# A change to a kernel

A Trainium2 kernel in raw Bass. Each change is traced through the code before it is run; then its result is given, and at the end why.

## The inputs

From the reference program:

~~~python
kernel_name = 'mk_gps_d2_gnn_r16_dc8b11'
~~~

The reference program's inputs, by name, type and shape:

~~~text
x: float32 [6250, 256]
src: int32 [106250]
dst: int32 [106250]
edge_attr_4: float32 [106250, 4]
edge_attr_8: float32 [106250, 8]
node_vec1: float32 [6250, 1]
L0_gnn_W: float32 [256, 256]
L0_gnn_att_src: float32 [4, 64]
L0_gnn_att_dst: float32 [4, 64]
L0_gnn_bias: float32 [256]
L0_mix_w_qkv: float32 [256, 768]
L0_mix_b_qkv: float32 [768]
L0_mix_kln_g: float32 [32]
L0_mix_kln_b: float32 [32]
L0_mix_vln_g: float32 [32]
L0_mix_vln_b: float32 [32]
L0_mix_w1: float32 [256, 256]
L0_mix_b1: float32 [256]
L0_mix_w2: float32 [256, 256]
L0_mix_b2: float32 [256]
L0_ffn_Wr: float32 [256, 8]
L0_ffn_br: float32 [8]
L0_ffn_W1: float32 [8, 256, 512]
L0_ffn_b1: float32 [8, 512]
L0_ffn_W2: float32 [8, 512, 256]
L0_ffn_b2: float32 [8, 256]
L0_ffn_gamma: float32 [256]
L0_ffn_beta: float32 [256]
L1_gnn_sc_w0: float32 [64, 64]
L1_gnn_sc_w1: float32 [64, 64]
L1_gnn_lin1_w0: float32 [64, 64]
L1_gnn_lin1_w1: float32 [64, 64]
L1_gnn_fc_w1: float32 [8, 64]
L1_gnn_fc_w2: float32 [64, 256]
L1_gnn_lin2_w00: float32 [64, 64]
L1_gnn_lin2_w01: float32 [64, 64]
L1_gnn_lin2_w10: float32 [64, 64]
L1_gnn_lin2_w11: float32 [64, 64]
L1_mix_Wqkv: float32 [1536, 256]
L1_mix_Wout: float32 [256, 512]
L1_mix_bout: float32 [256]
L1_ffn_attention_mask: float32 [8, 1, 1, 256]
L1_ffn_wr: float32 [256, 1]
L1_ffn_br: float32 [1]
L1_ffn_w1: float32 [256, 1024]
L1_ffn_b1: float32 [1024]
L1_ffn_w2: float32 [1024, 256]
L1_ffn_b2: float32 [256]
~~~

## The kernel

This version passes the check below. Parts that the changes do not touch are left out, as marked.

~~~python
from contextlib import ExitStack, contextmanager
import concourse.bass as bass
from concourse import mybir
F32 = mybir.dt.float32
I32 = mybir.dt.int32
BF16 = mybir.dt.bfloat16
U32 = mybir.dt.uint32
U16 = mybir.dt.uint16
ALU = mybir.AluOpType
ACT = mybir.ActivationFunctionType
AX = mybir.AxisListType
N = 6250
# ... lines 13 to 18 left out
P = 128
GT = 5
GE = P * GT
FULL = E // GE
GROUPS = FULL + 1
TAIL = (E - FULL * GE) // GT
ETILES = GROUPS * GT
SLOTS = 6
# ... lines 27 to 34 left out
T1 = SUB * ST
GE1 = P * T1
FULL1 = E // GE1
GROUPS1 = FULL1 + 1
REPEATED = GROUPS1 * GE1 - E
QB1 = -(-GROUPS1 // NB)
SLOTS1 = QB1 * NB
PER = 5
LAST = PER * CHUNKS
# ... lines 44 to 72 left out
def blocks(eng, body):
    for u in range(SLOTS):
        body(u, u, u, u, None)
    with eng.Fori(1, CHUNKS + 1) as k:
        for r in range(SLOTS):
            body(k * SLOTS + r, r, SLOTS, SLOTS * CHUNKS + SLOTS - 1, k)
    for u in range(SLOTS * (CHUNKS + 1), GROUPS):
        body(u, u % SLOTS, u, u, None)
def turns(eng, body):
    m = 2 * PER
    for g in range(m):
        body(g, g, g, g, g // PER)
    with eng.Fori(1, LAST // m) as k:
        for r in range(m):
            body(k * m + r, r, m, LAST // m * m - 1, k * 2 + r // PER)
    for g in range(LAST // m * m, GROUPS1):
        body(g, g % m, g, g, g // PER)
def hold(eng, sem, value):
    eng.wait_ge(sem, value)
    eng.nop(nofuse=True)
# ... lines 93 to 114 left out
def front0(env, acc, den, iota, adst_all):
    nc, a, sem, ident, ones, stats = (env[k] for k in ("nc", "a", "sem", "ident", "ones", "stats"))
    srcI, dstRel, baseI, spanI, iotaI = (env[k] for k in ("srcI", "dstRel", "baseI", "spanI", "iotaI"))
# ... lines 118 to 120 left out
    with ExitStack() as ctx:
        sb = lambda n, s, d=F32: ctx.enter_context(nc.sbuf_tensor("f0_" + n, s, d))
# ... lines 123 to 133 left out
        st = sb("st", [QB, NB, GE], I32)
        stf = sb("stf", [QB, NB, GE])
        dstI = sb("dst_i", [P, ETILES], I32)
        tailM = sb("tail_m", [1, TAIL * GT], I32)
        tailF = sb("tail_f", [1, TAIL * GT])
        gm, gmt = sb("gm", [QB, NB, 2]), sb("gmt", [1, 2])
        grow, sp_ = sb("grow", [1, GROUPS]), sb("sp", [1, GROUPS])
# ... lines 141 to 144 left out
        s_w, s_dst, s_src, s_mm, s_row, s_dp, s_tb, s_zp = (
# ... lines 146 to 152 left out
        with nc.Block() as block:
            @block.sync
            def _(sp):
# ... lines 156 to 167 left out
                def store(u, s):
                    sp.wait_ge(s_xnT, u + 1)
                    sp.dma_start(env["xnT_d"][0][:, :, bass.ds(u * CH, CH)], xnT[:, s, :, :]).then_inc(s_sx[s], 16)
                    sp.wait_ge(s_hrow, 2 * u + 2)
                    rows_dma(sp, tab_v[u], hrow[:, s, :, :], s_st[s])
                def store_dst(n, u0, m):
                    sp.wait_ge(s_dp, n)
                    rows_dma(sp, dst_v[:, bass.ds(u0, m), :],
                             parts[:, 0:2 * m, :, :].rearrange("p (u t) i c -> p u (t i c)", t=2), s_tb)
                def step(u, s, lo, hi):
# ... lines 178 to 182 left out
                    elif lo == 9:
# ... lines 184 to 186 left out
                    if lo == 5:
                        sp.wait_ge(s_c, 1)
                        turned("src", srcI, s_src)
# ... lines 190 to 205 left out
            def _(pool):
# ... lines 207 to 209 left out
                nc.gpsimd.memset(srcI[:, FULL * GT:ETILES], 0)
# ... lines 211 to 231 left out
            def _(v):
# ... lines 233 to 260 left out
                def relative():
                    nc.vector.tensor_copy(dstT[:, 0:FULL * GT], dstI[:, 0:FULL * GT])
                    nc.vector.tensor_copy(dstT[0:TAIL, FULL * GT:ETILES], dstI[0:TAIL, FULL * GT:ETILES])
                    v.wait_ge(s_row, 1)
                    nc.vector.tensor_copy(grow[:, :], pR[0:1, 0:GROUPS])
                    nc.vector.tensor_copy(baseI[:, 0:GROUPS], pR[0:1, 0:GROUPS])
                    v.drain()
                    nc.vector.tensor_tensor(out=sp_[:, :], in0=pR[0:1, GROUPS:2 * GROUPS], in1=grow[:, :], op=ALU.subtract)
                    v.drain()
                    nc.vector.tensor_reduce(spanI[:, :], sp_[:, :], AX.X, ALU.max)
                    nc.vector.tensor_tensor(out=dstRel[:, 0:ETILES].rearrange("p (g j) -> p g j", j=GT),
                                            in0=dstT[:, :].rearrange("p (g j) -> p g j", j=GT),
                                            in1=pR[:, 0:GROUPS].unsqueeze(2).broadcast_to([P, GROUPS, GT]), op=ALU.subtract)
                def finish(u, s):
# ... lines 275 to 278 left out
                    nc.vector.tensor_copy(stats[:, bass.ds(u * 2, 2), :], rn[:, s, :, :])
                def split(t0, n, stored):
                    if stored is not None:
                        v.wait_ge(s_tb, stored)
                    left = adst_all[:, bass.ds(t0, n), H0:2 * H0]
# ... lines 284 to 314 left out
            def _(act):
# ... lines 316 to 327 left out
                def turn(u, s, lo):
# ... lines 329 to 331 left out
                    nc.scalar.copy(xnT[:, s, :, :], pT[:, s % 2, 0:2 * CH].rearrange("p (k n) -> p k n", k=2))\
                      .then_inc(s_xnT, 1)
                def rows(u, s, lo):
                    if lo >= 4:
                        hold(act, s_st[s], (u // 4) * 32)
                    for t in range(2):
                        hold(act, s_h, 2 * u + t + 1)
                        nc.scalar.copy(hrow[:, s, t, :], pH[0:R, t, 0:TAB0])
                        nc.scalar.copy(adst_all[:, bass.ds(2 * u + t, 1), :], pH[0:R, t:t + 1, C:C + 8]).then_inc(s_hrow, 1)
# ... lines 341 to 353 left out
            def _(pe):
# ... lines 355 to 372 left out
                def ranges():
                    pe.wait_ge(s_mm, 1)
                    for i in range(2):
                        to = pR[:, GROUPS * i:GROUPS * i + GROUPS]
                        nc.tensor.matmul(to[:, 0:FULL], ones[0:QB, :], gdiag[:, i, :, :].rearrange("q b n -> q (b n)"),
                                         start=True, stop=True)
                        last = nc.tensor.matmul(to[:, FULL:GROUPS], ones[0:1, :], gmt[:, i:i + 1], start=True, stop=True)
                    last.then_inc(s_row, 1)
# ... lines 381 to 404 left out
                nc.gpsimd.inc_swdge_sem(dma_sems, [16 * groups] * len(dma_sems), mode="sub")
                clear(pool, sems)
def one_hots(nc, env, iota, out, g):
    return nc.vector.tensor_tensor(
        out=out, in0=iota.unsqueeze(1).broadcast_to([P, GT, W]),
        in1=env["dstRel"][:, bass.ds(g * GT, GT)].unsqueeze(2).broadcast_to([P, GT, W]), op=ALU.is_equal)
def component_columns(t, k, h):
    n = 2 * k + h
    return t[:, 0:64] if n == 0 else t[:, 63 + n:252 + n + 1:3]
def edges0(env, acc, den, pI, adst_all):
    nc, a, sem, ident, ones = (env[k] for k in ("nc", "a", "sem", "ident", "ones"))
    srcI, baseI, g0, g0b = env["srcI"], env["baseI"], env["g0"], env["g0b"]
    pself = env["pself"]
    HD = 32
    LATE = SLOTS * (CHUNKS + 1)
    KEYS = [LATE + i for i in (2, 3, 6, 7, 8, 9)]
    with ExitStack() as ctx:
        sb = lambda n, s, d=F32: ctx.enter_context(nc.sbuf_tensor("e0_" + n, s, d))
        pb = lambda n, s: ctx.enter_context(nc.psum_tensor("e0_" + n, s, F32))
        ix = sb("ix", [P, SLOTS, GT], I32)
        rows = sb("rows", [P, SLOTS, GT, TAB0])
        dw = sb("dw", [W, SLOTS, 3 * H0], BF16)
        oh = sb("oh", [P, SLOTS, GT, W])
        ohT = sb("ohT", [W, 2, GT, P], BF16)
        ee = sb("ee", [P, 6, GT, H0])
        lg = sb("lg", [P, GT, H0])
        p = sb("p", [P, 3, GT, D0])
        ohp = sb("ohp", [P, 3, GT, H0, W])
        wkv = env["wkv0"][:, :].rearrange("p (k n) -> p k n", k=3)
        xk = sb("xk", [128, 2, CH])
        sq = sb("sq", [R, 2 * C])
        kvb = sb("kvb", [R, 2 * C])
        ss, sd, ri = (sb(n, [R, 2, 16]) for n in ("ss", "sd", "ri"))
        kvn = sb("kvn", [R, 2, 4, 129])
        epst = sb("epst", [128, 1])
        pT = pb("pT", [128, 1024])
        pE = pb("pE", [P, 512])
        pU = pb("pU", [128, 2, 512])
        pKV, pS = pb("pKV", [128, 512]), pb("pS", [128, 512])
        iota = pI[:, 0:W]
        eq = pI[:, W:W + GT * W].rearrange("p (j n) -> p j n", n=W)
        s_row = env["s_rows"][0:GT]
        s_dw = [sem(f"e0_dw{i}") for i in range(SLOTS)]
        s_ix, s_oh, s_T, s_ohT, s_E, s_lg, s_ed, s_p, s_ohp, s_acc, s_add = (
            sem("e0_" + n) for n in ("ix", "oh", "T", "ohT", "E", "logits", "exponents", "p", "weighted", "acc", "added"))
# ... lines 450 to 465 left out
        wqT = env["wkv0"][:, 0:2 * C].rearrange("p (g n) -> p g n", g=2)
        wq = env["wkv0"][:, 2 * C:4 * C].rearrange("p (k n) -> p k n", k=2)
        m1 = wqkv[:, 0, 0:2 * C].rearrange("p (g n) -> p g n", g=2)
        kdiag, dcol = (wqkv[:, 1, C * i:C * i + C].rearrange("p (g n) -> p g n", g=2) for i in range(2))
        sA, kvT = (wqkv[:, 2, C * i:C * i + C].rearrange("p (g n) -> p g n", g=2) for i in range(2))
        s_fw = sem("fold_weights")
        s_f = {k: sem("fold_" + k) for k in ("wq", "qt", "qtc", "kd", "d", "dc", "kvT", "m", "mc", "g", "gc")}
        blank = sb("blank", [8 * T1, T1 // 2 * P])
        s_blank, s_zd, s_ew, s_kw, s_wo, s_t1, s_tc1 = (
            sem("ahead_" + n) for n in ("blank", "zeros", "weights", "key_weights", "out_weights", "turned", "copied"))
        s_td1 = [sem(f"ahead_stored{i}") for i in range(2)]
        s_am, s_amT, s_am1, s_amr, s_amrc, s_amb, s_gb = (
            sem("tab_" + n) for n in ("max", "T", "max1", "row", "row_copied", "broadcast", "self"))
        def one_pass():
            with nc.Block() as block:
                @block.gpsimd
                def _(pool):
                    def step(g, s, lo, hi, k):
                        if lo < SLOTS:
                            at = srcI[:, g * GT:(g + 1) * GT]
                        else:
                            at = ix[:, s, :]
                            hold(pool, s_ix, g - SLOTS + 1)
# ... lines 489 to 498 stand in the diff
                              .then_inc(s_row[j], 16)
                    blocks(pool, step)
                @block.sync
                def _(sp):
                    def tables():
                        sp.dma_start(wqkv[:, 0:2, :], a["L0_mix_w_qkv"].rearrange("(k p) n -> p k n", p=128))\
                          .then_inc(s_qw, 16)
                        sp.dma_start(wqkv[:, 2, :], a["L0_mix_b_qkv"].rearrange("(o n) -> o n", o=1)
                                     .broadcast_to([128, 3 * C])).then_inc(s_qw, 16)
                    def turned_ahead():
                        for b in range(2):
                            sp.dma_start(wk1[:, b, :].rearrange("p (i k) -> p i k", i=4),
                                         a["L1_mix_Wqkv"].rearrange("(i p) k -> p i k", p=128)[:, 4 + 4 * b:8 + 4 * b, :])\
                              .then_inc(s_kw, 16)
                    def blanks():
# ... lines 514 to 530 left out
                    def edge_mlp():
                        sp.wait_ge(s_zd, 16)
                        for j in range(T1):
# ... lines 534 to 558 left out
                    def ahead(lo, hi):
                        if lo == SLOTS - 1:
# ... lines 561 to 570 left out
                        if lo == GROUPS - 1:
                            for i in range(2):
                                sp.wait_ge(s_td1[i], 48)
                            output_inputs()
                            sp.wait_ge(s_ew, 16 * (T1 + 8 + 7))
                    def step(g, s, lo, hi, k):
                        if lo == 1:
                            tables()
                        base = sp.value_load(baseI[0:1, bass.ds(g, 1)], min_val=0, max_val=N)
                        if lo >= SLOTS:
                            sp.wait_ge(s_E, g - SLOTS + 1)
                        sp.dma_start(dw[:, s, :], env["dst_tab"][bass.ds(base, W), :]).then_inc(s_dw[s], 16)
                        ahead(lo, hi)
                        if k is not None and s == 0:
                            sp.wait_ge(s_kv, 2 * k)
                            sp.dma_start(xk[:, :, :], env["xnT_d"][0][:, :, bass.ds((k - 1) * CH, CH)]).then_inc(s_xk, 16)
                    blocks(sp, step)
                @block.scalar
                def _(act):
                    def stage(g, s, lo):
                        if lo >= SLOTS:
                            hold(act, s_acc, g - SLOTS + 1)
                            nc.scalar.copy(ix[:, s, :], srcI[:, bass.ds(g * GT, GT)]).then_inc(s_ix, 1)
                    def turn(g, s, lo):
                        if lo >= 2:
                            hold(act, s_E, g - 1)
                        hold(act, s_T, g + 1)
                        nc.scalar.copy(ohT[:, s % 2, :, :],
                                       pT[0:W, 0:P * GT].rearrange("p (j e) -> p j e", e=P))\
                          .then_inc(s_ohT, 1)
                    def store_turned(n):
                        b, k = n // 2, n % 2
                        to = (env["wkv1_d"][:, k, 512 * b:512 * b + 512] if n < 4 else
                              env["woT1_d"][:, 2 * k:2 * k + 2, :].rearrange("p k c -> p (k c)"))
                        act.wait_ge(s_tc1, n + 1)
                        act.dma_start(to, turned1[:, n % 2, :]).then_inc(s_td1[n % 2], 16)
                        if n == 1:
                            act.dma_start(wk1[:, 0, :].rearrange("p (k f) -> p k f", k=2),
                                          a["L1_mix_Wout"].rearrange("(k p) f -> p k f", p=128)).then_inc(s_wo, 16)
                    def step(g, s, lo, hi, k):
                        if lo == hi and lo - 1 in KEYS:
                            store_turned(KEYS.index(lo - 1))
                        if lo == 0:
                            for i in range(2):
                                turn(i, i, i)
                            act.wait_ge(s_gb, 1)
                            nc.scalar.activation(pself[:, :, :], g_[:, :, :], ACT.Exp)
                        if hi <= GROUPS - 3:
                            turn(g + 2, (s + 2) % SLOTS, lo + 2)
                        if k is not None and s in (0, 3):
                            act.wait_ge(s_kvb, 1)
                            hold(act, s_kvn, 2 * k + s // 3)
                            nc.scalar.copy(pKV[0:R, :], kvb[:, :]).then_inc(s_pb, 1)
                        if lo >= 3:
                            hold(act, s_acc, g - 2)
                        hold(act, s_ed, g + 1)
                        nc.scalar.activation(p[:, s % 3, :, 0:H0], ee[:, 4 + s % 2, :, :], ACT.Exp).then_inc(s_p, 1)
                        if hi <= GROUPS - 4:
                            stage(g + 3, (s + 3) % SLOTS, lo + 3)
                        if k is not None and s in (1, 4):
                            hold(act, s_kv, 2 * k + 1 + s // 4)
                            nc.scalar.activation(sq[:, :], pKV[0:R, :], ACT.Square).then_inc(s_sq, 1)
                        if k is not None and s in (2, 5):
                            t = s // 5
                            hold(act, s_ss, 2 * k - 1 + t)
                            nc.scalar.activation(sd[:, t, :], ss[:, t, :], ACT.Sqrt, bias=epst[0:R, :], scale=1.0 / HD)\
                              .then_inc(s_sd, 1)
                        if lo == SLOTS - 1:
                            act.wait_ge(s_bp, 1)
                            nc.scalar.copy(kvb[:, :], pKV[0:R, :]).then_inc(s_kvb, 1)
                    blocks(act, step)
                @block.vector
                def _(v):
                    def bounds():
                        nc.vector.tensor_reduce(amax[:, :], adst_all[:, :, 0:H0].rearrange("p t c -> p c t"), AX.X, ALU.max)\
                          .then_inc(s_am, 1)
                        hots(0, 0, 0)
                        v.wait_ge(s_amT, 1)
# ... lines 649 to 687 left out
                    def hots(g, s, lo):
                        if lo >= SLOTS:
                            v.wait_ge(s_acc, g - SLOTS + 1)
                        one_hots(nc, env, iota, oh[:, s, :, :], g).then_inc(s_oh, 1)
                    def add(g, s):
                        base = v.value_load(baseI[0:1, bass.ds(g, 1)], min_val=0, max_val=N)
                        v.wait_ge(s_acc, g + 1)
                        for q in range(2):
                            w = acc[D0 * q:D0 * (q + 1), :, bass.ds(base, W)]
                            part = pU[D0 * q:D0 * (q + 1), s % 2, 0:4 * W].rearrange("p (k h n) -> p k h n", k=2, h=2)
                            nc.vector.tensor_tensor(out=w, in0=w, in1=part[:, :, q, :], op=ALU.add)
                        w = den[:, bass.ds(base, W)]
                        nc.vector.tensor_tensor(out=w, in0=w, in1=pU[0:H0, s % 2, 4 * W:5 * W], op=ALU.add).then_inc(s_add, 1)
                    def exponents(g, s, lo):
                        for j in range(GT):
                            v.wait_ge(s_row[j], 16 * (g + 1))
# ... lines 704 to 779 left out
                    def step(g, s, lo, hi, k):
# ... lines 781 to 790 left out
                        if hi <= GROUPS - 3:
                            hots(g + 2, (s + 2) % SLOTS, lo + 2)
# ... lines 793 to 799 left out
                        if lo >= 1:
                            weighted(g - 1, (s - 1) % SLOTS, lo - 1)
# ... lines 802 to 832 left out
                        if lo == GROUPS - 1:
# ... lines 834 to 842 left out
                def _(pe):
# ... lines 844 to 850 left out
                    def logits(g, s, lo):
                        pe.wait_ge(s_ohT, g + 1)
                        pe.wait_ge(s_dw[s], (g // SLOTS + 1) * 16)
# ... lines 854 to 859 left out
                    def sums(g, s, lo):
# ... lines 861 to 871 left out
                        last.then_inc(s_acc, 1)
# ... lines 873 to 877 left out
                    def key_weights(n):
# ... lines 879 to 881 left out
                        elif n == 2:
# ... lines 883 to 941 left out
                    def step(g, s, lo, hi, k):
# ... lines 943 to 960 left out
                        if hi <= GROUPS - 3:
                            turn(g + 2, (s + 2) % SLOTS, lo + 2)
                        if lo >= 2:
                            sums(g - 2, (s - 2) % SLOTS, lo - 2)
                        if hi <= GROUPS - 2:
                            logits(g + 1, (s + 1) % SLOTS, lo + 1)
                        if lo == SLOTS - 1:
# ... lines 968 to 985 left out
                        if lo == GROUPS - 1:
                            sums(g - 1, (s - 1) % SLOTS, lo - 1)
                            sums(g, s, lo)
                    blocks(pe, step)
        window_loop(env, iota, one_pass, s_row, GROUPS,
                    s_dw + [s_ix, s_oh, s_eq, s_T, s_ohT, s_E, s_lg, s_ed, s_p, s_ohp, s_acc, s_add,
# ... lines 992 to 994 left out
                    W, GROUPS)
# ... lines 996 to 1002 left out
def back0(env, acc, den):
# ... lines 1004 to 1007 left out
    with ExitStack() as ctx:
        sb = lambda n, s, d=F32: ctx.enter_context(nc.sbuf_tensor("b0_" + n, s, d))
# ... lines 1010 to 1015 left out
        ds_ = sb("ds", [H0, 2, CH])
# ... lines 1017 to 1039 left out
        def loaded(eng, u, q, lo):
            if q >= 2:
                eng.wait_ge(s_ld[q], (u // 4 + 1) * 80)
            elif lo >= 2:
                eng.wait_ge(s_ld[q], (u // 4) * 80)
        with nc.Block() as block:
            @block.sync
            def _(sp):
                def load(u, s):
                    rows_dma(sp, xt[s][:, :, :], x_v[u], s_ld[s])
                    rows_dma(sp, ht[s][:, :, :], tab_v[u], s_ld[s])
                    sp.dma_start(xnT[s][:, :, :], env["xnT_d"][0][:, :, bass.ds(u * CH, CH)]).then_inc(s_ld[s], 16)
# ... lines 1052 to 1054 left out
                def store_turned(u, s):
                    sp.wait_ge(s_xT, u + 1)
                    sp.dma_start(env["xnT_d"][1][:, :, bass.ds(u * CH, CH)], xT[:, s, :, :]).then_inc(s_sx[s], 16)
# ... lines 1058 to 1076 left out
            def _(act):
                def pick(u, s, lo):
                    if lo >= 2:
                        hold(act, s_U, u - 1)
                    nc.scalar.copy(us[:, s, :, :].rearrange("c k (t p) -> c k t p", t=2),
                                   acc[:, :, bass.ds(u * CH, CH)].rearrange("c k (p t) -> c k t p", t=2))
                    nc.scalar.copy(ds_[:, s, :].rearrange("h (t p) -> h t p", t=2),
                                   den[:, bass.ds(u * CH, CH)].rearrange("h (p t) -> h t p", t=2)).then_inc(s_us, 1)
# ... lines 1085 to 1151 left out
            def _(v):
                def scales(u, s, lo):
                    if lo >= 2:
                        v.wait_ge(s_xx, u - 1)
                    nc.vector.tensor_copy(sc[:, s, :, :], sc_all[:, bass.ds(u * 2, 2), :]).then_inc(s_sc, 1)
# ... lines 1157 to 1160 left out
                def finish(u, s):
# ... lines 1162 to 1165 left out
                    nc.vector.tensor_copy(stats[:, bass.ds(u * 2, 2), :], rn[:, s, :, :])
                def step(u, q, lo, hi):
# ... lines 1168 to 1198 left out
                    nc.vector.tensor_tensor(out=dn[:, :, :], in0=pH[0:R, s, 2 * CH:2 * CH + 2 * H0].rearrange("p (t h) -> p t h", t=2),
                                            in1=pself[:, bass.ds(u * 2, 2), :], op=ALU.add).then_inc(s_dn, 1)
                    nc.vector.tensor_tensor(
                        out=ya[:, :, :].rearrange("p t (h c) -> p t h c", h=H0),
                        in0=ht[q][:, :, 0:C].rearrange("p t (h c) -> p t h c", h=H0),
                        in1=pself[:, bass.ds(u * 2, 2), :].unsqueeze(3).broadcast_to([R, 2, H0, D0]), op=ALU.mult)
# ... lines 1205 to 1292 left out
def ffn0(env, z):
# ... lines 1294 to 1297 left out
    with ExitStack() as ctx:
        sb = lambda n, s, d=F32: ctx.enter_context(nc.sbuf_tensor("m_" + n, s, d))
# ... lines 1300 to 1322 left out
        st = z[0:QB1, 2, 0:NB * GE1].bitcast(I32).rearrange("q (b e) -> q b e", b=NB)
        gm = sb("gm", [QB1, 2, NB, SUB])
        at = [0]
        def part(parts, n):
            at[0] += n
            return z[0:parts, 3, at[0] - n:at[0]]
        stf = part(QB1, NB * GE1).rearrange("q (b e) -> q b e", b=NB)
        dstT, dstI, gB = part(P, SLOTS1 * T1), part(P, SLOTS1 * T1).bitcast(I32), part(P, SLOTS1 * SUB)
# ... lines 1331 to 1342 left out
        srcI, dstRel, gd = env["srcI"], env["dstRel"], env["gf1_d"]
        s_dst, s_src, s_mm, s_gd, s_row = (sem("m_" + n) for n in ("dst", "src", "minmax", "range", "range_rows"))
# ... lines 1345 to 1352 left out
        with nc.Block() as block:
            @block.sync
            def _(sp):
                def load(u, s):
                    rows_dma(sp, x1[:, s, :, :], x1_v[u], s_ld[s])
                    sp.dma_start(xnT[:, s, :, :], env["xnT_d"][1][:, :, bass.ds(u * CH, CH)]).then_inc(s_ld[s], 16)
# ... lines 1359 to 1370 left out
                def ranges_back():
                    sp.wait_ge(s_gd, 32)
                    sp.dma_start(grow[:, :, :], gd.rearrange("(o i) g -> o i g", o=1)).then_inc(s_row, 16)
                    sp.dma_start(gB[:, :], gd[0:1, :].broadcast_to([P, SLOTS1 * SUB])).then_inc(s_row, 16)
                def experts():
                    sp.wait_ge(s_e, 1)
                    es = [sp.value_load(ei[0:1, j:j + 1], min_val=0, max_val=E8 - 1) for j in range(2)]
                    for j, e in enumerate(es):
                        sp.dma_start(w1[:, j, :, :], a["L0_ffn_W1"][bass.ds(e, 1)].rearrange("e (k p) f -> p (e k) f", p=128))\
                          .then_inc(s_w1[j], 16)
                    for j, e in enumerate(es):
                        sp.dma_start(b1[:, j * NF // 2:(j + 1) * NF // 2],
                                     a["L0_ffn_b1"][bass.ds(e, 1)].rearrange("e (f p) -> p (e f)", p=128)).then_inc(s_b1, 16)
                    for j, e in enumerate(es):
                        sp.dma_start(w2[:, j * NF // 2:(j + 1) * NF // 2, :],
                                     a["L0_ffn_W2"][bass.ds(e, 1)].rearrange("e (f p) n -> p (e f) n", p=128))\
                          .then_inc(s_w2, 16)
                        sp.dma_start(b2[:, j, :], a["L0_ffn_b2"][bass.ds(e, 1)].broadcast_to([R, C])).then_inc(s_w2, 16)
# ... lines 1389 to 1404 left out
                def store(u, s):
# ... lines 1406 to 1408 left out
                    sp.dma_start(env["xnT_d"][2][:, :, bass.ds(u * CH, CH)], xT[:, s, :, :]).then_inc(s_sx[s], 16)
                def step(u, s, lo, hi):
# ... lines 1411 to 1413 left out
                    if lo == 0:
# ... lines 1415 to 1420 left out
                        sp.dma_start(srcI[:, 0:SLOTS1 * T1], a["src_tiles1"]).then_inc(s_src, 16)
# ... lines 1422 to 1442 left out
            def _(act):
# ... lines 1444 to 1449 left out
                def rows(u, s, lo):
# ... lines 1451 to 1453 left out
                    for t in range(2):
                        last = nc.scalar.activation(trow[:, s, t, :], pY[:, t * C:t * C + C], ACT.Copy,
                                                    scale=attr[:, bass.ds(u * 2 + t, 1)])
                    last.then_inc(s_row2, 1)
                def turn(u, s, lo):
# ... lines 1459 to 1462 left out
                    nc.scalar.copy(xT[:, s, :, :], pT[:, 0:2 * CH].rearrange("p (k n) -> p k n", k=2)).then_inc(s_xT, 1)
# ... lines 1464 to 1504 left out
            def _(v):
# ... lines 1506 to 1549 left out
                def relative():
                    v.wait_ge(s_row, 32)
                    nc.vector.tensor_copy(env["baseI"][:, :], grow[:, 0, :])
                    nc.vector.tensor_tensor(out=sp_[:, :], in0=grow[:, 1, :], in1=grow[:, 0, :], op=ALU.subtract)
                    nc.vector.tensor_tensor(out=dstRel[:, 0:SLOTS1 * T1].rearrange("p (g j) -> p g j", j=ST),
# ... lines 1555 to 1559 left out
                    nc.vector.memset(dstRel[:, FULL1 * T1:FULL1 * T1 + whole * ST], -1.0)
                    nc.vector.memset(dstRel[0:part, FULL1 * T1 + whole * ST:FULL1 * T1 + whole * ST + ST], -1.0)
# ... lines 1562 to 1585 left out
                def step(u, q, lo, hi):
# ... lines 1587 to 1595 left out
                    nc.vector.tensor_copy(sc[:, :, :], stats[:, bass.ds(u * 2, 2), :])
# ... lines 1597 to 1638 left out
                    nc.vector.tensor_copy(stats[:, bass.ds(u * 2, 2), :], rn[:, :, :])
# ... lines 1640 to 1699 left out
                    output(u, s, lo)
                    if lo >= 1:
                        turn(u - 1, (s + 1) % 2, lo - 1)
                    if lo >= 2:
                        rows(u - 2, s % 2, lo - 2)
                    if lo == CHUNKS - 1:
                        turn(u, s % 2, lo)
                        rows(u - 1, (s + 1) % 2, lo)
                        rows(u, s % 2, lo)
                sweep(pe, CHUNKS, step, 4)
def edges1(env, z):
    nc, a, sem, ident = (env[k] for k in ("nc", "a", "sem", "ident"))
    srcI, baseI = env["srcI"], env["baseI"]
    PAIRS = T1 // 2
    QW = SUB * W1
    HID = 512
    with ExitStack() as ctx:
        sb = lambda n, s, d=F32: ctx.enter_context(nc.sbuf_tensor("e1_" + n, s, d))
        pb = lambda n, s: ctx.enter_context(nc.psum_tensor("e1_" + n, s, F32))
        ix = sb("ix", [P, PER, T1], I32)
        rows = sb("rows", [P, PER, T1, C])
        edges = sb("edges", [P, PER, 12 * T1])
        es, ea = (edges[:, :, n * T1:m * T1].rearrange("p s (j f) -> p s j f", f=m - n) for n, m in ((0, 8), (8, 12)))
        esT = sb("esT", [8 * T1, 2, P])
        w1, w2 = env["e1_w1"], env["e1_w2"]
        hT = sb("hT", [128, 2, PAIRS, P])
        oh = sb("oh", [P, 2, T1, 4, W1])
        msg = sb("msg", [P, 2, T1, 8, 64])
        us = sb("us", [QW, 512])
        wkv = sb("wkv", [128, 2, 2 * HID])
        xk = env["m_gam"][:, :, 0:CH]
        kc, vc = (env[n][:, :].rearrange("p (i c) -> p i c", i=2) for n in ("keys", "values"))
        small = env["pself"][:, :, :].rearrange("p t h -> p (t h)")
        ssk, ssv, ab, sd, ri = (small[:, TILES + 16 * i:TILES + 16 * i + 16].rearrange("p (t h) -> p t h", t=2) for i in range(5))
        ta = small[:, TILES + 80:TILES + 88]
        pH = pb("pH", [128, 512])
        pT = pH[0:8 * T1, P * PAIRS:P * (PAIRS + 1)]
        pW, pU, pKV, pS = pb("pW", [P, 4, 512]), pb("pU", [128, 512]), pb("pKV", [128, 512]), pb("pS", [128, 512])
        iota = pW[:, 3, C:C + W1]
        eq = pW[:, 3, C + W1:C + W1 + T1 * W1].rearrange("p (j n) -> p j n", n=W1)
# ... lines 1740 to 1743 left out
        s_row = env["s_rows"][0:T1]
        s_es = [sem(f"e1_es{i}") for i in range(PER)]
        s_ix, s_T, s_esT, s_F, s_h, s_W, s_msg, s_eq, s_oh, s_acc, s_us, s_flip, s_add = (
            sem("e1_" + n) for n in ("ix", "T", "esT", "F", "silu", "W", "msg", "equal", "oh", "acc", "copied", "flip",
                                     "added"))
        s_wk, s_xk, s_kv, s_read, s_ab, s_sd, s_ri, s_vs, s_gram, s_cp = (
            sem("k1_" + n) for n in ("weights", "x", "products", "read", "squares", "deviations", "scales", "scaled",
                                     "gram", "kept"))
        s_wf, s_dT, s_M, s_m1, s_G, s_wl = (sem("g1_" + n) for n in ("weights", "masked", "M", "m1", "G", "later"))
        def region(i):
            n = 2 * (i % 2)
            return pW[:, n:n + 2, C * (i // 2):C * (i // 2) + C]
        def in_chunks(hi):
            return hi < LAST
        def behind_chunk(lo):
            return PER <= lo < LAST + PER
        def one_pass():
            with nc.Block() as block:
                @block.gpsimd
                def _(pool):
                    def step(g, r, lo, hi, c):
                        if lo < PER:
                            at = srcI[:, g * T1:(g + 1) * T1]
                        else:
                            at = ix[:, r % PER, :]
                            hold(pool, s_ix, g - PER + 1)
# ... lines 1770 to 1779 stand in the diff
                              .then_inc(s_row[j], 16)
                    turns(pool, step)
                @block.sync
                def _(sp):
                    def chunk(c):
                        sp.dma_start(xk[:, :, :], env["xnT_d"][2][:, :, bass.ds(c * CH, CH)]).then_inc(s_xk, 16)
                    def step(g, r, lo, hi, c):
                        s = r % PER
                        if lo >= PER:
                            sp.wait_ge(s_T, g - PER + 1)
                            sp.wait_ge(s_oh, g - PER + 1)
                        sp.dma_start(edges[:, s, :], a["edge_tiles1"][g]).then_inc(s_es[s], 16)
                        if lo == 1:
                            chunk(0)
                            sp.dma_start(wkv[:, :, :], env["wkv1_d"]).then_inc(s_wk, 16)
                        if in_chunks(hi) and lo >= PER and s == 3:
                            sp.wait_ge(s_kv, 4 * c)
                            chunk(c)
                        if lo == LAST + 1:
                            sp.wait_ge(s_kv, 4 * CHUNKS)
                            sp.dma_start(woT, env["woT1_d"]).then_inc(s_wf, 16)
                            sp.dma_start(wq, a["L1_mix_Wqkv"].rearrange("(i p) k -> p i k", p=128)[:, 0:4, :])\
                              .then_inc(s_wf, 16)
                            sp.dma_start(env["b1_wr"], a["L1_ffn_wr"].rearrange("k o -> o k").broadcast_to([R, C]))\
                              .then_inc(s_wl, 16)
                        if lo == GROUPS1 - 1:
                            sp.wait_ge(s_G, 1)
                            for u, (xt, xnT) in enumerate(second_inputs(env)):
                                rows_dma(sp, xt, env["chunk_view"](env["x_d"][1])[u], s_wl)
                                sp.dma_start(xnT, env["xnT_d"][2][:, :, u * CH:u * CH + CH]).then_inc(s_wl, 16)
                            sp.wait_ge(s_wl, 16 * 7)
                    turns(sp, step)
                @block.scalar
                def _(act):
                    def stage(g, s, lo):
                        if lo >= PER:
                            hold(act, s_msg, PAIRS * (g - PER + 1))
                            nc.scalar.copy(ix[:, s, :], srcI[:, bass.ds(g * T1, T1)]).then_inc(s_ix, 1)
                    def attributes(g, s, lo):
                        if lo >= 2:
                            hold(act, s_F, g - 1)
                        hold(act, s_T, g + 1)
                        nc.scalar.copy(esT[:, s % 2, :], pT).then_inc(s_esT, 1)
                    def silu(g, s, lo):
                        if lo >= 2:
                            hold(act, s_W, PAIRS * (g - 1))
                        hold(act, s_F, g + 1)
                        nc.scalar.activation(hT[:, s % 2, :, :],
                                             pH[:, 0:128 * PAIRS].rearrange("p (i e) -> p i e", e=128)[:, :, 0:P],
                                             ACT.Silu, scale=8.0 ** -0.5).then_inc(s_h, 1)
                    def copied(g, lo):
                        if lo >= 1:
                            hold(act, s_flip, g)
                        hold(act, s_acc, g + 1)
                        nc.scalar.copy(us[:, :], pU[0:QW, :]).then_inc(s_us, 1)
                    def squares(c, n, lo):
                        t, b = n // 2, n % 2
                        if lo >= PER:
                            hold(act, s_gram, 2 * c - 1 + t)
                        hold(act, s_kv, 4 * c + n + 1)
                        nc.scalar.copy((kc, vc)[b][0:R, t, :], pKV[0:R, :]).then_inc(s_cp, 1)
                        act.wait_ge(s_cp, 4 * c + n + 1)
                        for h in range(8):
                            head = pKV[0:R, 64 * h:64 * h + 64]
                            last = nc.scalar.activation(head, head, ACT.Square, accum_out=(ssk, ssv)[b][:, t, h:h + 1])
                        last.then_inc(s_read, 1)
                    def root(c, t):
                        hold(act, s_ab, 2 * c + t + 1)
                        nc.scalar.activation(sd[:, t, :], ab[:, t, :], ACT.Sqrt).then_inc(s_sd, 1)
                    def scaled(c, t):
                        hold(act, s_ri, 2 * c + t + 1)
                        hold(act, s_read, 4 * c + 2 * t + 2)
                        for h in range(8):
                            last = nc.scalar.activation(vc[0:R, t, 64 * h:64 * h + 64], vc[0:R, t, 64 * h:64 * h + 64],
                                                        ACT.Copy, scale=ri[:, t, h:h + 1])
                        last.then_inc(s_vs, 1)
                    def step(g, r, lo, hi, c):
                        q = r % PER
                        if lo == 0:
                            nc.scalar.activation(ta[0:1, 0:1], env["ones"][0:1, 0:1], ACT.Silu)
                            attributes(0, 0, 0)
                            silu(0, 0, 0)
                        if hi <= GROUPS1 - 4:
                            stage(g + 3, (q + 3) % PER, lo + 3)
                        if hi <= GROUPS1 - 2:
                            attributes(g + 1, r + 1, lo + 1)
                        if in_chunks(hi) and q >= 1:
                            squares(c, q - 1, lo)
                        if lo >= 1:
                            copied(g - 1, lo - 1)
                        if hi <= GROUPS1 - 2:
                            silu(g + 1, r + 1, lo + 1)
                        if behind_chunk(lo) and q == 0:
                            root(c - 1, 1)
                        if behind_chunk(lo) and q == 1:
                            scaled(c - 1, 1)
                        if in_chunks(hi) and q == 3:
                            root(c, 0)
                        if in_chunks(hi) and q == 4:
                            scaled(c, 0)
                        for n in range(2):
                            if lo == LAST + 7 + 2 * n:
                                act.wait_ge(s_M, n + 1)
                                nc.scalar.copy(kc[:, n, :], pKV[:, :]).then_inc(s_m1, 1)
                        if lo == LAST + 11:
                            act.wait_ge(s_G, 1)
                            nc.scalar.copy(env["g0"][:, :, :], pKV[:, :].rearrange("p (k c) -> p k c", k=2))
                        if lo == GROUPS1 - 1:
# ... lines 1888 to 1891 left out
                def _(v):
                    def base_of(g, i):
                        return v.value_load(baseI[0:1, bass.ds(g * SUB + i, 1)], min_val=0, max_val=N)
                    def add(g, lo, i, base):
# ... lines 1896 to 1899 left out
                        w = z[:, :, bass.ds(base, W1)]
# ... lines 1901 to 1911 left out
                    def step(g, r, lo, hi, c):
                        q, s = r % PER, r % 2
# ... lines 1914 to 1918 left out
                        nc.vector.tensor_tensor(
                            out=eq, in0=iota.unsqueeze(1).broadcast_to([P, T1, W1]),
                            in1=env["dstRel"][:, bass.ds(g * T1, T1)].unsqueeze(2).broadcast_to([P, T1, W1]),
                            op=ALU.is_equal).then_inc(s_eq, 1)
                        if lo >= 2:
                            v.wait_ge(s_acc, g - 1)
                        v.wait_ge(s_es[q], (c + 1) * 16)
                        v.wait_ge(s_eq, g + 1)
                        nc.vector.tensor_tensor(
                            out=oh[:, s, :, :, :], in0=eq.unsqueeze(2).broadcast_to([P, T1, 4, W1]),
                            in1=ea[:, q, :, :].unsqueeze(3).broadcast_to([P, T1, 4, W1]), op=ALU.mult).then_inc(s_oh, 1)
                        bases = []
                        for i in range(PAIRS):
# ... lines 1932 to 1934 left out
                            for j in (2 * i, 2 * i + 1):
                                v.wait_ge(s_row[j], 16 * (g + 1))
                            v.wait_ge(s_W, g * PAIRS + i + 1)
# ... lines 1938 to 1946 left out
                            last.then_inc(s_msg, 1)
# ... lines 1948 to 1963 left out
                        if lo == GROUPS1 - 1:
# ... lines 1965 to 1970 left out
                def _(pe):
                    def front(g, s, lo, c):
# ... lines 1973 to 1975 left out
                        nc.tensor.transpose(pT, edges[:, s, 0:8 * T1], ident[:, :])\
                          .then_inc(s_T, 1)
                    def first(g, r):
                        hold(pe, s_esT, g + 1)
                        for i in range(PAIRS):
# ... lines 1981 to 1983 left out
                    def second(g, r, lo, i):
                        if i == 0:
                            pe.wait_ge(s_h, g + 1)
                            if lo >= 1:
                                pe.wait_ge(s_msg, g * PAIRS)
                        elif i == 1:
                            pe.wait_ge(s_oh, g + 1)
                        else:
                            pe.wait_ge(s_msg, g * PAIRS + 1)
# ... lines 1993 to 1996 left out
                    def sums(g, r, lo, j):
                        if j == 0:
                            pe.wait_ge(s_msg, (g + 1) * PAIRS)
# ... lines 2000 to 2010 left out
                        if j == ST - 1:
                            last.then_inc(s_acc, 1)
# ... lines 2013 to 2056 left out
                    def step(g, r, lo, hi, c):
                        q = r % PER
# ... lines 2059 to 2065 left out
                        if hi <= GROUPS1 - 2:
                            front(g + 1, (q + 1) % PER, lo + 1, c + (1 if q == PER - 1 else 0))
# ... lines 2068 to 2072 left out
                        if hi <= GROUPS1 - 2:
# ... lines 2074 to 2086 left out
                        if lo == GROUPS1 - 1:
# ... lines 2088 to 2092 left out
        window_loop(env, env["iotaW"][:, :], one_pass, s_row, GROUPS1,
                    s_es + [s_ix, s_T, s_esT, s_F, s_h, s_W, s_msg, s_eq, s_oh, s_acc, s_us, s_flip, s_add,
# ... lines 2095 to 2099 left out
def back1(env, z):
# ... lines 2101 to 2104 left out
    with ExitStack() as ctx:
        sb = lambda n, s, d=F32: ctx.enter_context(nc.sbuf_tensor("b1_" + n, s, d))
# ... lines 2107 to 2123 left out
        def loaded(eng, u, q, lo):
            if q == 2:
                eng.wait_ge(s_ld[q], (u // 3 + 1) * 48)
            elif lo >= 2:
                eng.wait_ge(s_ld[q], (u // 3) * 48)
        with nc.Block() as block:
            @block.sync
            def _(sp):
                def load(u, s):
                    rows_dma(sp, xt[s][:, :, :], x2_v[u], s_ld[s])
                    sp.dma_start(xnT[s][:, :, :], env["xnT_d"][2][:, :, bass.ds(u * CH, CH)]).then_inc(s_ld[s], 16)
# ... lines 2135 to 2161 left out
            def _(act):
                def pick(u, s, lo):
                    if lo >= 2:
                        hold(act, s_A, u - 1)
                    nc.scalar.copy(zs[:, s, :, :].rearrange("c b (t p) -> c b t p", t=2),
                                   z[:, :, bass.ds(u * CH, CH)].rearrange("c b (p t) -> c b t p", t=2)).then_inc(s_zs, 1)
                def gated(u, s, lo):
# ... lines 2169 to 2171 left out
                    for t in range(2):
                        gate = attr[:, bass.ds(u * 2 + t, 1)]
# ... lines 2174 to 2204 left out
            def _(v):
                def weigh(u, s):
# ... lines 2207 to 2210 left out
                    nc.vector.tensor_reduce(wsel[:, bass.ds(u * 2, 2)], pr[:, :, :], AX.X, ALU.add)
# ... lines 2212 to 2266 left out
def ffn1(env):
# ... lines 2268 to 2277 left out
    with ExitStack() as ctx:
        sb = lambda n, s, d=F32: ctx.enter_context(nc.sbuf_tensor("o_" + n, s, d))
# ... lines 2280 to 2284 left out
        onesB, before, beforeB = sb("onesB", [R, R], BF16), sb("before", [R, 2, R]), sb("beforeB", [R, 2, R], BF16)
        tri, triB = sb("tri", [2 * TILES, 2 * TILES + 1]), sb("triB", [2 * TILES, 2 * TILES + 1], BF16)
        rungI, rung = sb("rung_i", [R, LADDER], I32), sb("rung", [R, LADDER])
# ... lines 2288 to 2304 left out
        stepI, steps = sb("steps_i", [R, CT], I32), sb("steps", [R, CT])
        colI, col = sb("col_i", [R, R], I32), sb("col", [R, R])
        tI, tF = sb("t_i", [R, TILES], I32), sb("t_f", [R, TILES])
        pI, pF = sb("p_i", [R, 2], I32), sb("p_f", [R, 2])
# ... lines 2309 to 2312 left out
        cI = sb("c_i", [R, CT], I32)
# ... lines 2314 to 2323 left out
        s_w, s_iota, s_tri, s_cast, s_cnt, s_tot, s_col, s_colb, s_pre, s_ob, s_rp, s_A, s_B, s_ix = (
            sem("o_" + n) for n in ("weights", "iota", "triangles", "casts", "counts", "totals", "columns", "columns_spread",
                                    "prefixes", "tiles", "rows", "onehots", "gathered", "ix"))
# ... lines 2327 to 2329 left out
        def select(v):
# ... lines 2331 to 2434 left out
            v.drain().then_inc(s_ix, 1)
            ts(kept[:, :], late[:, :], -1.0, 1.0, ALU.mult, ALU.add)
            v.drain()
        with nc.Block() as block:
# ... lines 2439 to 2446 left out
            def _(pool):
# ... lines 2448 to 2486 left out
                pool.wait_ge(s_ix, 1)
# ... lines 2488 to 2502 left out
            def _(act):
                nc.scalar.copy(onesB[:, :], ones[0:R, 0:R]).then_inc(s_cast, 1)
                act.wait_ge(s_tri, 1)
                nc.scalar.copy(beforeB[:, :, :], before[:, :, :])
                nc.scalar.copy(triB[:, :], tri[:, :]).then_inc(s_cast, 1)
# ... lines 2508 to 2513 left out
                def inputs(u):
# ... lines 2515 to 2518 left out
                    nc.scalar.copy(xnT[:, u % 2, :, 0:n],
# ... lines 2520 to 2645 left out
def gps_kernel(nc, a, out):
# ... lines 2647 to 2650 left out
    with nc.allow_non_contiguous_dma(reason="bias columns and rows of a strided weight"), ExitStack() as ctx:
        sb = lambda n, s, d=F32: ctx.enter_context(nc.sbuf_tensor(n, s, d))
        env = dict(
# ... lines 2654 to 2661 left out
            ew1_d=dram("edge_w1", (8 * T1, T1 // 2, P)),
# ... lines 2663 to 2666 left out
            spanI=sb("span", [1, 1], I32),
# ... lines 2668 to 2670 left out
            srcI=sb("src", [P, max(ETILES, SLOTS1 * T1)], I32),
            dstRel=sb("dst_rel", [P, max(ETILES, SLOTS1 * T1)]),
            baseI=sb("base", [1, SLOTS1 * SUB], I32),
            iotaI=sb("iota_i", [P, W], I32), iotaW=sb("iota", [P, W]))
        env["s_rows"] = [ctx.enter_context(nc.semaphore(f"edge_rows{i}")) for i in range(max(GT, T1, 6))]
# ... lines 2676 to 2702 left out
        with ExitStack() as second:
            z = second.enter_context(nc.sbuf_tensor("sum1", [128, 4, NPAD], F32))
            for name, shape in (("b1_sc", [128, 2, 128]), ("b1_lin2", [128, 2, 64]),
                                ("e1_w1", [8 * T1, T1 // 2, 128]), ("e1_w2", [128, C]),
# ... lines 2707 to 2720 left out
def tiles1(index):
# ... lines 2722 to 2724 left out
    return slots.transpose(2, 0, 1, 3).reshape(P, SLOTS1 * T1)
def edges1_rows(of8, of4):
    import numpy as np
    def grouped(t):
        t = np.concatenate([t[0:FULL1 * GE1], t[E - GE1:E]]).reshape(GROUPS1, SUB, P, ST, t.shape[1])
        return t.transpose(0, 2, 1, 3, 4).reshape(GROUPS1, P, -1)
# ... lines 2731 to 2752 left out
~~~

## The check

Each version is built for the chip and then run in the instruction-level simulator with its race detector on. The run must end, and the outputs must be finite and agree with the reference within bounds. A version can fail by a data race, a semaphore race, a deadlock, NaN or inf, wrong values, a read of memory that it has not written, or a refusal by the build. The simulator fills memory that was never written with NaN and refuses most reads of bytes that still belong to an earlier tile.

## Change 1, to the kernel above

~~~diff
--- before.py
+++ after.py
@@ -489,10 +489,10 @@
                         for j in range(GT):
                             if lo >= 1:
                                 hold(pool, s_row[j], 16 * g)
-                            if j == 3:
-                                hold(pool, s_row[1], 16 * (g + 1))
-                            elif j == 0 and lo >= 1:
-                                hold(pool, s_row[GT - 2], 16 * g)
+                            if j >= 2:
+                                hold(pool, s_row[j - 2], 16 * g + 1)
+                            elif lo >= 1:
+                                hold(pool, s_row[GT - 2 + j], 16 * g - 15)
                             nc.gpsimd.indirect_dma_start(
                                 out=rows[:, s, j, :], out_offset=None, in_=env["tab0"],
                                 in_offset=bass.IndirectOffsetOnAxis(ap=at[:, j:j + 1], axis=0))\
@@ -1770,10 +1770,10 @@
                         for j in range(T1):
                             if lo >= 1:
                                 hold(pool, s_row[j], 16 * g)
-                            if j == 3:
-                                hold(pool, s_row[1], 16 * (g + 1))
-                            elif j == 0 and lo >= 1:
-                                hold(pool, s_row[T1 - 2], 16 * g)
+                            if j >= 2:
+                                hold(pool, s_row[j - 2], 16 * g + 1)
+                            elif lo >= 1:
+                                hold(pool, s_row[T1 - 2 + j], 16 * g - 15)
                             nc.gpsimd.indirect_dma_start(
                                 out=rows[:, r % PER, j, :], out_offset=None, in_=env["tab1"],
                                 in_offset=bass.IndirectOffsetOnAxis(ap=at[:, j:j + 1], axis=0))\
~~~

### Trace

1. Diff, hunk by hunk.
 - Hunk 1 (`edges0`, Pool queue, `rows` with 6 slots by GT = 5 tiles): the wait on `s_row[1]` at `16 * (g + 1)` before j = 3 and the wait on `s_row[GT - 2]` at `16 * g` before j = 0 go. New: for j = 2, 3, 4 a wait on `s_row[j - 2]` at `16 * g + 1`; for j = 0, 1 with lo >= 1 a wait on `s_row[GT - 2 + j]` at `16 * g - 15`.
 - Hunk 2 (`edges1`, `rows` with PER = 5 slots by T1 tiles): the same substitution with T1. No buffer, shape or increment changes in either hunk.

2. T1. `pH` is 512 wide and `pT` is `pH[0:8 * T1, P * PAIRS:P * (PAIRS + 1)]`, so PAIRS is at most 3 and T1 at most 6. The branch `else: pe.wait_ge(s_msg, g * PAIRS + 1)` for i = 2 indicates PAIRS = 3, so T1 = 6. `env["s_rows"]` has `max(GT, T1, 6)` = 6 members, and `s_row = env["s_rows"][0:T1]` has indices 0..5. New indices: j - 2 gives 0..3, T1 - 2 + j gives 4, 5. In `edges0`, j - 2 gives 0..2 and GT - 2 + j gives 3, 4. All are in range.

3. First trip, `edges0`, g = 0, lo = 0. j = 0 and j = 1 issue with no row wait. j = 2 waits `s_row[0]` >= 1, j = 3 waits `s_row[1]` >= 1, j = 4 waits `s_row[2]` >= 1. Each awaited gather stands earlier in the same Pool stream and adds 16 with `.then_inc(s_row[j], 16)`. Nothing later on Pool is needed for it to complete.

4. Second trip, g = 1. j = 0: `hold(pool, s_row[j], 16 * g)` waits `s_row[0]` >= 16, then `s_row[3]` >= 1. j = 1: `s_row[1]` >= 16, then `s_row[4]` >= 1. j = 2: `s_row[2]` >= 16, then `s_row[0]` >= 17, whose increments come from the gather just issued at j = 0 of g = 1. The smallest threshold of the `elif` is 1, never negative, since lo >= 1 implies g >= 1.

5. Middle trip in the Fori, g = 12 (k = 2, r = 0), lo = SLOTS. j = 0: `s_row[0]` >= 192, `s_row[3]` >= 177. After 12 groups (0..11) that semaphore reaches 192, and 177 lies within group 11's gather. j = 4: `s_row[4]` >= 192, `s_row[2]` >= 193, within group 12's own gather. The thresholds are affine in g, as `16 * g` already was. Last trip, g = GROUPS - 1: j = 4 asks `16 * (GROUPS - 1) + 1`, below the final 16 * GROUPS. `edges1` with g = 10 gives `s_row[4]` >= 145 after totals of 160, likewise reachable. No wait names an unissued gather, so no cycle arises.

6. Does a partial count make a semaphore ambiguous? The Trainium skill's DMA page says that on SWDGE all 16 engines post a +1, and that only the full 16 shows that the data landed; it warns about two DMAs in flight on one semaphore. The unchanged line `hold(pool, s_row[j], 16 * g)` stands before every gather with lo >= 1. So gather g on `s_row[j]` is issued only after gathers 0..g-1 on it posted everything. Count 16g + 1 can then come only from gather g. Which of its engines posts first is undetermined, but no other DMA instruction can meet the threshold. A checker that treats the 16 engine posts as different increments could object; this is the residual risk.

7. Does anything use the partial wait as proof of data? Pool reads no `rows`. In `edges0` Vector waits `v.wait_ge(s_row[j], 16 * (g + 1))` for each j, and in `edges1` for `j in (2 * i, 2 * i + 1)`, also at 16 * (g + 1). Both are full counts and untouched. The consumers never relied on Pool's pacing.

8. Slot reuse of `rows`. Group g = 6 of `edges0` rewrites slot 0. `hold(pool, s_ix, g - SLOTS + 1)` asks `s_ix` >= 1, and Scalar raises it only after `hold(act, s_acc, g - SLOTS + 1)`, so group 0's sums are done. These follow group 0's products, reached behind the full row counts. In `edges1`, g = 5 needs `s_ix` >= 1, raised after `hold(act, s_msg, PAIRS * (g - PER + 1))` = 3, when all three pairs of group 0 have been formed. The removed waits carried no part of this.

9. Reuse of `ix`. A gather might still read its index column while Scalar rewrites it. The rewrite of slot s needs the same `s_acc` or `s_msg`, which lies behind Vector's full waits for every j of the old group. That closes it without the removed lines. Groups with lo below SLOTS or PER read `srcI`, which the printed passes only read.

10. Descriptor backlog. The old code could have the previous group's last gather and 0, 1, 2 outstanding; the new code paces at distance two, though a partial count does not retire the gather. The hard bound is still the own-semaphore hold: at most one gather per semaphore, 5 or 6 in all. With 128 row indices each that is some hundreds of descriptor pairs. The 16 KiB per partition carveout over 16 partitions per ring is 256 KiB, or 16384 descriptors of 16 B. There is ample room.

11. End of pass. `inc_swdge_sem(dma_sems, [16 * groups] ..., mode="sub")` removes 16 * GROUPS. Pool's new waits precede the end of its block program, and Vector has waited for the final full count of every row semaphore. No increment is pending at the subtraction. The body of `window_loop` is partly left out; its printed subtraction matches the unchanged increment total.

12. Weighing. No data race, bad index, cycle or changed value follows from the printed lines. The riskiest new access is the wait at `16 * g + 1` in mid-DMA; `hold(pool, s_row[j], 16 * g)` makes its source a single gather, and Vector's full waits guard the data. A semaphore-race report on the partial count is the chief alternative. The forecast is a pass.

Verdict before the run: it passes the check (chance of passing: 70 in 100).

### Result

The version failed with a semaphore race.

~~~text
SemaphoreRace: Pool (I-1686) waits for semaphore $100 edge_rows0 >= 1, which can be met part-way through Pool (I-1681) (incremented it to 16): on hardware the wait may pass before all of it has landed.
~~~

## Trying a fix

Pool instruction I-1686 waits for edge_rows0 at 1, while I-1681 raises that semaphore to 16. In `edges0`, edge_rows0 is `s_row[0]`. At g = 0 the gather of j = 0 adds 16, and the hold before j = 2 asks `16 * g + 1` = 1. The 16 posts come from separate engines, so a count of 1 can pass with most of the gather outstanding. Step 6 established that only one gather can meet the count, but not that this gather is complete. The branch `elif lo >= 1` repeats the slip: `16 * g - 15` is the first post of group g - 1. Both `edges1` holds match. Each hold needs its gather's full total: `16 * (g + 1)` in the same group and `16 * g` across the group boundary. This keeps the spacing of two.

~~~diff
--- before.py
+++ after.py
@@ -491,7 +491,7 @@
                                 hold(pool, s_row[j], 16 * g)
                             if j >= 2:
-                                hold(pool, s_row[j - 2], 16 * g + 1)
+                                hold(pool, s_row[j - 2], 16 * (g + 1))
                             elif lo >= 1:
-                                hold(pool, s_row[GT - 2 + j], 16 * g - 15)
+                                hold(pool, s_row[GT - 2 + j], 16 * g)
                             nc.gpsimd.indirect_dma_start(
                                 out=rows[:, s, j, :], out_offset=None, in_=env["tab0"],
@@ -1772,7 +1772,7 @@
                                 hold(pool, s_row[j], 16 * g)
                             if j >= 2:
-                                hold(pool, s_row[j - 2], 16 * g + 1)
+                                hold(pool, s_row[j - 2], 16 * (g + 1))
                             elif lo >= 1:
-                                hold(pool, s_row[T1 - 2 + j], 16 * g - 15)
+                                hold(pool, s_row[T1 - 2 + j], 16 * g)
                             nc.gpsimd.indirect_dma_start(
                                 out=rows[:, r % PER, j, :], out_offset=None, in_=env["tab1"],
~~~

All four holds now stop at the total of a whole gather, so none can pass part-way through one. Each awaited gather stands two places earlier on Pool, already issued, so no cycle arises. Increments, buffers and the subtraction of `16 * groups` stay as they were. The kernel before the change used the same full thresholds at j = 3 and j = 0. The remaining risk is a second fault in left-out lines, which seems small. Chance of passing: 94 in 100.

The patched version passed the check.

The run confirms that whole-gather totals at all four holds remove the fault; it tested both hunks together, and not on a chip. The spacing of two before every gather stays. Given up is the permission to issue at the first post of the gather two back, so at most two gathers are outstanding instead of 5 or 6. The message does not name `edges0`; the placing there is likely, since `edges1` uses the same semaphores.

## Why change 1 failed

The deciding rule is the checker's: a wait that part of a DMA's increment can satisfy is refused. Before the change, the Pool row holds asked only for multiples of 16.

For this fault only the checker objects, by the printed code. Pool's gathers read no `rows`, `hold(pool, s_row[j], 16 * g)` keeps one gather per semaphore, and Vector waits for full counts. An early pass changes only the pacing.

The trace in hindsight. Step 6 went wrong, although step 3 had already written the failing wait: "j = 2 waits `s_row[0]` >= 1". Step 6 took uniqueness of the source as sufficient. It named the objection that a checker could treat the engine posts separately and called it residual risk, and step 12 weighed it below a pass.

The arithmetic was enough to raise that weight. The diff replaces whole counts by thresholds of remainder 1 modulo 16, while the Trainium skill's DMA page asks for waits at multiples of 16. Step 3 placed the first such wait in group 0, so it needed no rare timing. The patched version keeps the indices of the new waits and changes only their thresholds.

Step 7's finding that no consumer relies on the partial wait holds for the data, but it does not answer a check on the wait itself. Steps 8 and 9, on slot reuse and `ix` reuse, also hold.

To carry over. When a change alters a wait on a semaphore that starts at 0 and that only DMAs raise, by 16 each, reduce each threshold modulo 16: any remainder that has to come from a DMA which the waiting engine does not yet know complete can be met part-way through that DMA, and the checker refuses it even when a single DMA is in flight and no data depends on the wait. A multiple of 16 is enough only if no DMA that the wait does not count can raise the semaphore early; here `hold(pool, s_row[j], 16 * g)` sees to that.
